# A change to a kernel

A Trainium2 kernel in raw Bass. Each change is traced through the code before it is run; then its result is given, and at the end why.

## The inputs

From the reference program:

~~~python
kernel_name = 'mk_prb_d1_jaxref_r8_b359a5'
~~~

The reference program's inputs, by name, type and shape:

~~~text
L0_attn_x: float32 [8, 512, 128]
L0_attn_in_proj_w: float32 [644, 128]
L0_attn_conv_w: float32 [384, 4]
L0_attn_conv_b: float32 [384]
L0_attn_dt_bias: float32 [4]
L0_attn_lambda_base: float32 [4, 32]
L0_attn_theta_base: float32 [4, 32]
L0_attn_theta_w1: float32 [128, 48]
L0_attn_theta_w2: float32 [48, 128]
L0_attn_viscosity_eta: float32 [4, 32]
L0_attn_D: float32 [4]
L0_attn_norm_w: float32 [256]
L0_attn_out_proj_w: float32 [128, 256]
L0_ffn_k0: bool [256, 512]
L0_ffn_k1: bool [512, 512]
L0_ffn_k2: bool [512, 128]
L0_ffn_s0: float32 []
L0_ffn_s1: float32 []
L0_ffn_s2: float32 []
~~~

## The kernel

This version passes the check below. Parts that the changes do not touch are left out, as marked.

~~~python
import math
from contextlib import ExitStack
import numpy as np
import concourse.bass as bass
from concourse import mybir
ALU = mybir.AluOpType
ACT = mybir.ActivationFunctionType
AX_X = mybir.AxisListType.X
F32 = mybir.dt.float32
F16 = mybir.dt.float16
U8 = mybir.dt.uint8
I32 = mybir.dt.int32
SEQS, T, D = 8, 512, 128
INNER, HEADS, HEAD, BLK = 256, 4, 64, 32
STATE = 2 * BLK
TAPS = 4
LORA = 48
HALF = 64
CH = 128
NCH = T // CH
MLP = 512
MT = MLP // 128
EPS = 1e-5
CLIP = math.pi / 2
XSCALE = 16.0
WSCALE = 256.0
PS = XSCALE * WSCALE
SUB = 64
XBUFS = 3
NSUB = T // SUB
LEVELS = [1, 2, 4, 8, 16, 32]
SAFE = 40.0
SPREAD = 0.999 * SAFE ** 2
MEAN = 1 / math.sqrt(INNER)
# ... lines 35 to 49 stand in the diff
def view(t, part, parts, offset, dims):
    pitch = t[:].ap[0][0]
    return bass.AP(t, part * pitch + offset, [[pitch, parts], *dims])
CONST_PARTS = {}
def constants():
    p = np.arange(128)
    parts = {}
    parts["ident"] = np.eye(128)
    s_, t_ = p[:, None], p[None, :]
    parts["causal"] = (s_ <= t_) * 1.0
    parts["restart"] = np.tile((np.arange(T) % SUB != 0) * 1.0, (128, 1))
    for m in LEVELS:
        t = np.array([a + m + i for a in range(0, CH, 2 * m) for i in range(m)])
        parts[f"level{m}"] = ((p[:, None] // (2 * m) == t[None, :] // (2 * m)) & (p[:, None] % (2 * m) < m)) * 1.0
    at = 0
    for name, a in parts.items():
        CONST_PARTS[name] = (at, at + a.shape[1])
        at += a.shape[1]
    return np.concatenate(list(parts.values()), 1).astype(np.float32)
CONSTANTS = constants()
class Signal:
    def __init__(self, ctx, nc, name, steps):
        self.sem = ctx.enter_context(nc.semaphore(name))
        self.steps = steps
    def at(self, n, step):
        return n * self.steps + step
    def done(self, n):
        return n * self.steps + self.steps
class Level(Signal):
    def at(self, n, step):
        return (n - SEQS) * self.steps + step
    def done(self, n):
        return (n - SEQS) * self.steps + self.steps
def build(nc, a, consts, out):
    ctx = ExitStack()
    with ctx:
        def sb(name, shape, dt=F32):
            return ctx.enter_context(nc.sbuf_tensor(name, shape, dt))
        def sem(name):
            return ctx.enter_context(nc.semaphore(name))
        def signal(name, steps):
            return Signal(ctx, nc, name, steps)
        bank = [ctx.enter_context(nc.psum_tensor(f"bank{i}", [128, 512], F32)) for i in range(8)]
        gbanks = {True: [bank[4], bank[5], bank[0], bank[1]], False: [bank[4 + h % 2] for h in range(HEADS)]}
        EMPTIED = (2, 3, 0, 1)
        const = sb("const", [128, CONSTANTS.shape[1]])
        def c_(name):
            lo, hi = CONST_PARTS[name]
            return const[:, lo:hi]
        ident = c_("ident")
        wdt = sb("wdt", [HEADS, D])
        wout = sb("wout", [128, INNER])
        cw = sb("cw", [128, 3, TAPS])
        conv_bias = sb("conv_bias", [128, INNER])
        cb_row = sb("cb_row", [1, INNER])
        cb_col = sb("cb_col", [128, 1])
        dtb = sb("dtb", [128, HEADS])
        skip = sb("skip", [128, HEADS])
        lam = sb("lam", [128, 1])
        base = sb("base", [128, 1])
        eta = sb("eta", [128, 1])
        normw = sb("normw", [128, 2])
# ... lines 112 to 114 left out
        k1u = sb("k1u", [128, MT, MLP], U8)
        k2u = sb("k2u", [128, MT, D], U8)
        s012 = sb("s012", [128, 3])
        XW = [sb(f"XW{k}", [128, TAPS, INNER], F16) for k in range(2)]
# ... lines 119 to 124 left out
        W1 = sb("W1", [128, MT, MLP], F16)
        W2 = sb("W2", [128, MT, D], F16)
        sign = sb("sign", [128, 3])
        negs = sb("negs", [128, 3])
        abss = sb("abss", [128, 3])
        w1s = sb("w1s", [128, 2])
        w0s = sb("w0s", [128, 1])
# ... lines 132 to 151 left out
        PAD = TAPS - 1
# ... lines 153 to 230 left out
        rows_in = sem("rows_and_lora_loaded")
        out_proj_in = sem("out_projection_loaded")
        mlp_in = sem("mlp_weights_loaded")
        late_in = sem("late_columns_loaded")
        x_in = [sem(f"x_loaded{p}") for p in range(XBUFS)]
        o_out = [sem(f"out_stored{p}") for p in range(2)]
        set_dve = sem("setup_vector")
        set_act = sem("setup_scalar")
# ... lines 239 to 265 left out
        s_conv = signal("bc_taps_summed", TAPS - 1)
# ... lines 267 to 272 left out
        a_dtb = signal("dt_repeated", 1)
# ... lines 274 to 305 left out
        t_h1 = signal("mlp1", MT)
# ... lines 307 to 323 left out
        row_loads = [
            (tw1[:], a["theta_w1"]),
            (cb_row[:], a["conv_b"][0:INNER].rearrange("(o c) -> o c", o=1)),
            (s012[:, 0:1], row_all(a["s0"], 1)),
            (s012[:, 1:2], row_all(a["s1"], 1)),
            (s012[:, 2:3], row_all(a["s2"], 1)),
# ... lines 330 to 335 left out
        mlp_loads = [
            (k0u[:], a["k0"].rearrange("(t p) f -> p t f", p=128)),
            (k1u[:], a["k1"].rearrange("(t p) f -> p t f", p=128)),
            (k2u[:], a["k2"].rearrange("(t p) f -> p t f", p=128)),
        ]
        late_loads = [
# ... lines 342 to 356 left out
        MLP_BANKS = [bank[4], bank[5], bank[4], bank[5]]
        MLP0_FIRST = [bank[4], bank[5], bank[2], bank[1]]
        MLP1_FIRST = [bank[5], bank[4], bank[0], bank[5]]
# ... lines 360 to 363 left out
        def mlp1_banks(n):
            return MLP1_FIRST if is_first(n) else MLP1_LAST if is_last(n) else MLP_BANKS
# ... lines 366 to 384 left out
        def _(sp):
# ... lines 386 to 408 left out
            with nc.allow_non_contiguous_dma("small columns of weights"):
# ... lines 410 to 417 left out
                for dst, src in late_loads:
                    sp.dma_start(dst, src).then_inc(late_in, 16)
# ... lines 420 to 449 left out
        def _(v):
            nd = [0]
            def setup(ins, linked=True):
                nd[0] += 1
                ins.then_inc(set_dve, 1)
                if linked:
                    v.wait_ge(set_dve, nd[0])
# ... lines 457 to 459 left out
            def chain(signal_, n):
                count = [0]
                def step(ins, linked=True, by=1):
                    count[0] += by
                    ins.then_inc(signal_.sem, by)
                    assert count[0] <= signal_.steps
# ... lines 466 to 482 left out
            def xn_low(n):
                v.wait_ge(a_xnT.sem, a_xnT.done(n))
                step = chain(s_xl, n)
                step(V.scalar_tensor_tensor(xl[:, PAD:], xn_bank(n)[:], XSCALE, xh[:, PAD:], ALU.mult, ALU.subtract), linked=False)
            def dt_input(n):
                v.wait_ge(t_dt.sem, t_dt.done(n))
                step = chain(s_dt, n)
                bias = view(dtb, 0, 128, 0, [[0, NCH], [1, HEADS]])
                step(V.scalar_tensor_tensor(dv[:], dt_in, 1.0 / PS, bias, ALU.mult, ALU.add), linked=False)
                step(V.scalar_tensor_tensor(dvs[:], dt_in, 1.0 / PS, bias, ALU.mult, ALU.add))
# ... lines 493 to 528 left out
            def phases(n, between=None, ahead_of_scan=None):
# ... lines 530 to 542 left out
                step(V.tensor_tensor(pend[:], ends, pint[:], ALU.subtract))
# ... lines 544 to 553 left out
                step(V.tensor_tensor(phl[:], phl[:], ph[:], ALU.subtract), linked=False)
                assert step.count[0] == PHASE_STEPS
            def exponents(n, fast, between=None, ahead_of_clip=None):
# ... lines 557 to 574 left out
                assert step.count[0] == s_ph.steps, step.count
# ... lines 576 to 632 left out
            def b_and_k_im(n):
# ... lines 634 to 637 left out
                other_half(step, Bim, (subs(Kim), br), (subs(Kre), bi), ALU.subtract, subs)
            def decayed_general(n, part):
# ... lines 640 to 646 left out
                dst, first, second, op = (
                    (X[:, 1, :], (cbre[:], pcs), (cbim[:], psn), ALU.subtract),
                    (X[:, 3, :], (cbre[:], psn), (cbim[:], pcs), ALU.add),
                    (Qre[:], (cres[:], ec[:]), (cims[:], es[:]), ALU.subtract),
# ... lines 651 to 656 left out
            def flag_raised():
# ... lines 658 to 660 left out
                V.tensor_scalar(above[:], top[:], 0.0, None, ALU.is_gt).then_inc(flag_top, 1)
# ... lines 662 to 729 left out
            def low_half(sig, high, lo, ready, n, f, banks):
                v.wait_ge(ready.sem, ready.at(n, f + 1))
                V.scalar_tensor_tensor(lo[:, f, :], banks[f][:], 0.0, high[:, f, :], ALU.max, ALU.subtract).then_inc(sig.sem, 1)
# ... lines 733 to 752 left out
            def pipelined(n, p, pq, stored, has_back, has_front, has_next):
                def masks():
                    for h in EMPTIED:
                        g_base(n - 1, True, h)
                def gates(slot):
                    gated(n - 1, pq)
                    h0_low(n, 0)
                    h0_low(n, 1)
                def low_tiles():
                    h0_low(n, 2)
                    h0_low(n, 3)
                if not has_front:
                    masks()
                    add_mlp(n - 1, (n - 1) % XBUFS)
                    states(n - 1)
                    flag_raised()
                    gated_by_halves(n - 1, pq)
                    mean_squares(n - 1)
                    final(n - 1, pq, stored)
                    return
                if not has_next:
                    masks()
                    thetas(n)
                    phases(n)
                    states(n - 1)
                    exponents(n, True)
                    gates(3)
                    decayed(n, 0)
                    low_tiles()
                    decayed(n, 1)
                    h1_low(n, 0)
                    mean_squares(n - 1)
                    b_times_rotated_im(n)
                    decayed(n, 2)
                    h1_low(n, 1)
                    b_and_k_im(n)
                    h1_low(n, 2)
                    final(n - 1, pq, stored, out_in_last)
                    h1_low(n, 3)
                    largest()
                    return
                early_layernorm(n + 1)
                masks()
                thetas(n)
                phases(n)
                states(n - 1)
                exponents(n, True, gates, low_tiles)
                xn_low(n + 1)
                decayed(n, 0)
                mean_squares(n - 1)
                h1_low(n, 0)
                decayed(n, 1)
                h1_low(n, 1)
                dt_input(n + 1)
                dt_steps(n + 1)
                final(n - 1, pq, stored)
                k_re_times_b(n)
                h1_low(n, 2)
                h1_low(n, 3)
                decayed(n, 2)
                bc_taps(n + 1)
                add_mlp(n, n % XBUFS)
# ... lines 815 to 823 stand in the diff
                h1_low(n, 0)
                decayed(n, 0)
                h1_low(n, 1)
                decayed(n, 1)
                setup(V.tensor_tensor(sffn[:], abss[:, 0:1], abss[:, 1:2], ALU.mult))
                setup(V.tensor_scalar(sffn[:], sffn[:], s012[:, 2:3], 16.0, ALU.mult, ALU.mult))
                assert nd[0] == SETUP, nd
                dt_input(n + 1)
                k_re_times_b(n)
                dt_steps(n + 1)
                h1_low(n, 2)
                decayed(n, 2)
                h1_low(n, 3)
                bc_taps(n + 1)
                add_mlp(n, n % XBUFS)
            setup(V.memset(xh[:, 0:PAD], 0.0))
            setup(V.memset(xl[:, 0:PAD], 0.0))
            setup(V.memset(minus_half[:], -0.5))
            setup(V.memset(halfpi[:], math.pi / 2))
            setup(V.memset(CB[:], 0.0))
            setup(V.memset(biasrow[:], PS / BIAS_SCALE))
            setup(V.memset(spread[:], -SPREAD))
            setup(V.memset(poff[:], 0.0))
            setup(V.memset(minus_one[:], -1.0))
            layernorm(0, 0, 16)
            v.wait_ge(in_proj_in, 16 * len(in_proj_loads))
            for k in range(TAPS):
                for t in range(2):
                    setup(V.tensor_scalar(scaled[:, 2 * k + t, :], win[:, 2 + t, :], cw[:, t, k:k + 1], None, ALU.mult), False)
            def pair(high, low, src, scale):
                setup(V.tensor_scalar(high, src, scale, None, ALU.mult))
                setup(V.scalar_tensor_tensor(low, src, scale, high, ALU.mult, ALU.subtract), False)
            def low(high, low_, src, made):
                v.wait_ge(set_act, made)
                setup(V.scalar_tensor_tensor(low_, src, WSCALE, high, ALU.mult, ALU.subtract), False)
# ... lines 859 to 864 stand in the diff
                    setup(V.tensor_tensor(w0d[:], k0u[:, 0, :], k0u[:, 1, :], ALU.subtract), False)
                low(XW[0][:, k, :], XW[1][:, k, :], tap_bank[k][:, 0:INNER], k + 1)
            low(DTW[0][:], DTW[1][:], bank[5][:, 0:HEADS], TAPS + 1)
            assert nd[0] == SETUP_DT, nd
            xn_low(0)
            v.wait_ge(rows_in, 16 * len(row_loads))
            for k in range(2):
                setup(V.memset(TW1[k][:, LORA:], 0.0), False)
            pair(TW1[0][:, 0:LORA], TW1[1][:, 0:LORA], tw1[:], WSCALE)
            assert nd[0] == SETUP_TW, nd
            dt_input(0)
            low(BCW[0][:], BCW[1][:], tap_bank[0][:, INNER:INNER + 128], TAPS + 2)
            assert nd[0] == SETUP_BC, nd
            pair(CB[0:1, :], CB[BLK:BLK + 1, :], cb_row[:], BIAS_SCALE)
            assert nd[0] == SETUP_ROWS, nd
# ... lines 880 to 894 stand in the diff
            first_turn(0)
            for i in range(SEQS // 2 - 1):
                pipelined(2 * i + 1, 1, 0, 16 * i + 1, True, True, True)
                pipelined(2 * i + 2, 0, 1, 16 * i + 1, True, True, True)
            last = SEQS // 2 - 1
            pipelined(SEQS - 1, 1, 0, 16 * last + 1, True, True, False)
            pipelined(SEQS, 0, 1, 16 * last + 1, True, False, False)
            flag = general_needed(v)
            with nc.If(flag > 0):
                with v.Fori(0, SEQS // 2) as i:
                    for p in range(2):
                        n = SEQS + 2 * i + p
                        layernorm(n, p, 16 * i + 16 * (SEQS // XBUFS + 1) + 16)
                        xn_low(n)
                        dt_input(n)
                        dt_steps(n)
                        bc_taps(n)
                        thetas(n)
                        x_times_dt(n, p)
                        phases(n)
                        for f in range(MT):
                            h0_low(n, f)
                        exponents(n, False)
                        k_exponents(n)
                        for f in range(MT):
                            h1_low(n, f)
                        for part in range(6):
                            decayed_general(n, part)
                        add_mlp(n, p, False)
                        for h in range(HEADS):
                            g_base(n, False, h)
                        step = chain(s_g[False], n)
                        step.count[0] = HEADS
                        step.link()
                        for k, m in enumerate(LEVELS):
                            level_arg(n, k, m)
                            level_mul(n, k, m)
                            level_take(n, k, m, step)
                        for c in range(NST[False]):
                            state_general(n, c)
                        gated(n, p)
                        mean_squares(n)
                        final(n, p, 16 * i + 16 * (SEQS // 2 + p) + 1)
                v.nop()
            with nc.Else():
                v.nop()
            v.nop()
        @block.scalar
        def _(act):
            A = nc.scalar
            with nc.allow_non_contiguous_dma("small columns of weights"):
                for dst, src in in_proj_loads:
                    act.dma_start(dst, src).then_inc(in_proj_in, 16)
                for dst, src in row_loads:
                    act.dma_start(dst, src).then_inc(rows_in, 16)
            act.wait_ge(set_dve, SETUP_MEMSETS)
            def step(sig, ins, by=1):
                ins.then_inc(sig.sem, by)
            def prepare(ins):
                ins.then_inc(set_act, 1)
            def normalised(n, buf):
                act.wait_ge(s_rstd.sem, s_rstd.done(n))
                for c in range(NCH):
                    step(a_xn, A.activation(xn[:, c, :], xtok[buf][:, c, :], ACT.Identity, bias=shift[:, c:c + 1],
                                            scale=rstd[:, c:c + 1]))
            def xn_t(n):
                act.wait_ge(t_T.sem, t_T.done(n))
                step(a_xnT, A.activation(xh[:, PAD:], xn_bank(n)[:], ACT.Copy, scale=XSCALE))
            def dt_exp(n):
                act.wait_ge(s_dt.sem, s_dt.at(n, 3))
                step(a_dte, A.activation(de[:], dneg[:], ACT.Exp))
            def tanh_lora(n):
                act.wait_ge(t_l1.sem, t_l1.done(n))
                step(a_tanh, A.activation(th1[:], bank[3][:, 0:T // 2], ACT.Tanh, scale=1 / PS))
            def silu_x(n, p, k):
# ... lines 970 to 973 left out
                step(a_silu, A.activation(x2s[p][:, 2 * half:2 * half + 2, :], bank[6 + half][:], ACT.Silu, scale=1 / PS))
            def x_bias(n, half):
                if not (isinstance(n, int) and n < 2):
                    act.wait_ge(s_gate.sem, s_gate.done(n - 2))
                step(a_bias, A.activation(bank[6 + half][:].rearrange("p (c e) -> p c e", e=INNER),
                                          view(conv_bias, 0, 128, 0, [[0, 2], [1, INNER]]), ACT.Copy, scale=PS))
            def x_bias_general(n):
                act.wait_ge(s_gate.sem, s_gate.done(n - 1))
                for half in (1, 0):
                    step(a_bias, A.activation(bank[6 + half][:].rearrange("p (c e) -> p c e", e=INNER),
                                              view(conv_bias, 0, 128, 0, [[0, 2], [1, INNER]]), ACT.Copy, scale=PS))
            def silu_bc(n, fast):
# ... lines 986 to 996 left out
                step(a_bc, A.activation(bc2[:], bcsum[:], ACT.Silu, bias=cb_col[:, 0:1], scale=1 / PS))
            def newest_tap(n):
                act.wait_ge(t_bc.sem, t_bc.done(n))
                step(a_tap, A.activation(bcsum[:], bank[2][:], ACT.Copy, scale=cw[:, 2, PAD:TAPS]))
            def dt_repeated(n):
                act.wait_ge(s_dt.sem, s_dt.done(n))
                step(a_dtb, A.copy(dtb32[:], view(dt, 0, 128, 0, [[1, NCH * HEADS], [0, BLK]])))
            def silu_z(n, p):
                act.wait_ge(t_z.sem, t_z.done(n))
                for half in range(2):
                    step(a_silu, A.activation(z2s[p][:, half, :], bank[6 + half][:], ACT.Silu, scale=1 / PS))
            def theta_input(n):
                act.wait_ge(t_l2.sem, t_l2.done(n))
                for lo, of in ((0, bank[3]), (T // 2, spread_bank(n))):
                    cols = slice(lo, lo + T // 2)
                    step(a_th, A.activation(tin[:, cols], of[:, cols], ACT.Identity, bias=base[:, 0:1]))
            def decay_rate(n):
                act.wait_ge(s_ph.sem, s_ph.at(n, 1))
                step(a_sq, A.activation(sq[:], theta[:], ACT.Square))
                act.wait_ge(a_sq.sem, a_sq.done(n))
                step(a_nl, A.activation(nl[:], sq[:], ACT.Identity, bias=neglam[:, 0:1], scale=negeta[:, 0:1]))
            def trig(n):
                act.wait_ge(s_ph.sem, s_ph.at(n, PHASE_STEPS))
                step(a_trig, A.activation(psn, phl[:], ACT.Sin, scale=TURN))
                step(a_abs, A.activation(pabs[:], phl[:], ACT.Abs))
                act.wait_ge(a_abs.sem, a_abs.done(n))
                step(a_trig, A.activation(pcs, pabs[:], ACT.Sin, scale=-TURN, bias=halfpi[:, 0:1]))
            def decay_up(n):
                act.wait_ge(s_ph.sem, s_ph.done(n))
                step(a_exp, A.activation(growth[:], cum3[:, 0, :], ACT.Exp, scale=-1.0))
            def decay_down(n):
                act.wait_ge(s_kq.sem, s_kq.at(n, 2))
                step(a_exp, A.activation(growth[:], cum3[:, 0, :], ACT.Exp))
            def range_checked(n):
                step(a_exp, A.activation(sq[:], cum3[:, 0, :], ACT.Square))
                act.wait_ge(a_exp.sem, a_exp.at(n, 3))
                step(a_exp, A.activation(sq[:], sq[:], ACT.Relu, bias=spread[:, 0:1], accum_out=beyond[:, n:n + 1]))
            def decays_general(n):
                act.wait_ge(s_tail.sem, s_tail.done(n))
                step(a_exp, A.activation(E[:], diff[:], ACT.Exp))
                step(a_exp, A.activation(E2[:], cum3[:, 0, :], ACT.Exp))
                step(a_exp, A.activation(aend[:], view(cum3, 0, 128, SUB - 1, [[SUB, NSUB]]), ACT.Exp), by=2)
            def level_exps(n):
                act.wait_ge(s_kqg.sem, s_kqg.done(n))
                for k in range(NL):
                    act.wait_ge(s_lvarg.sem, s_lvarg.at(n, k + 1))
                    step(a_lv, A.activation(E[:], arg[:], ACT.Exp))
            def mlp_high(sig, ready, hi, n, tiles=range(MT), banks=MLP_BANKS):
                for f in tiles:
                    act.wait_ge(ready.sem, ready.at(n, f + 1))
                    step(sig, A.activation(hi[:, f, :], banks[f][:], ACT.Relu))
            def kt_copies(n, fast):
                act.wait_ge(t_kt.sem, t_kt.at(n, 1))
                step(a_kt, A.copy(KT[:, 0:2, :, :], (bank[3] if is_last(n) else bank[0])[:]))
                act.wait_ge(t_kt.sem, t_kt.at(n, 2))
                if is_last(n):
                    step(a_kt, A.copy(KT[:, 2, :, :], bank[3][:, 0:256]))
                elif fast:
                    step(a_kt, A.copy(KT[:, 2, :, :], bank[1][:, 0:256]))
                else:
                    step(a_kt, A.copy(KT[:, 2:4, :, :], bank[1][:]))
            def squares(n):
                for half in range(2):
                    act.wait_ge(s_gate.sem, s_gate.at(n, 2 * half + 2 if is_last(n) else half + 3))
# ... lines 1061 to 1083 stand in the diff
                mlp_high(a_h1, t_h1, h1h, n, (1,), MLP1_FIRST)
                decay_down(n)
                mlp_high(a_h1, t_h1, h1h, n, (2,), MLP1_FIRST)
                dt_exp(n + 1)
                newest_tap(n + 1)
                range_checked(n)
                mlp_high(a_h1, t_h1, h1h, n, (3,), MLP1_FIRST)
                prepare(A.activation(W2[:], k2u[:], ACT.Identity, bias=minus_one[:, 0:1], scale=2.0))
                for h in range(HEADS):
                    prepare(A.activation(skip_eye[:, h, :], ident, ACT.Copy, scale=skip[:, h:h + 1]))
            def pipelined(n, p, has_back, has_front, has_next):
                if has_front:
                    silu_x(n, p, 0)
                    silu_x(n, p, 1)
                    tanh_lora(n)
                    dt_repeated(n)
                    theta_input(n)
                    silu_bc(n, True)
                    silu_z(n, p)
                if has_back:
                    kt_copies(n - 1, True)
                if has_front:
                    decay_rate(n)
                if has_next:
                    normalised(n + 1, (n + 1) % XBUFS)
                if has_front:
                    trig(n)
                if has_front and not has_next:
                    mlp_high(a_h0, t_h0, h0h, n, (0, 1), MLP0_LAST)
                    decay_up(n)
                    mlp_high(a_h0, t_h0, h0h, n, (2, 3), MLP0_LAST)
                    squares(n - 1)
                    decay_down(n)
                    mlp_high(a_h1, t_h1, h1h, n, (0,), MLP1_LAST)
                    range_checked(n)
                    mlp_high(a_h1, t_h1, h1h, n, (1, 2, 3), MLP1_LAST)
                    return
                if has_front:
                    mlp_high(a_h0, t_h0, h0h, n, (0, 1))
                if has_back:
                    squares(n - 1)
                if has_front:
                    mlp_high(a_h0, t_h0, h0h, n, (2, 3))
                if has_next:
                    xn_t(n + 1)
                if has_front:
                    decay_up(n)
                    mlp_high(a_h1, t_h1, h1h, n, (0,))
                if has_next:
                    x_bias(n + 1, 1)
                if has_front:
                    decay_down(n)
                    mlp_high(a_h1, t_h1, h1h, n, (1,))
                    range_checked(n)
                if has_next:
                    x_bias(n + 1, 0)
                    dt_exp(n + 1)
                    newest_tap(n + 1)
                if has_front:
                    mlp_high(a_h1, t_h1, h1h, n, (2, 3))
            def high(dst, src):
                prepare(A.activation(dst, src, ACT.Copy, scale=WSCALE))
            A.activation(table[:], halfpi[:], ACT.Exp)
            normalised(0, 0)
            act.wait_ge(set_pe, 1)
            for k in range(TAPS):
                high(XW[0][:, k, :], tap_bank[k][:, 0:INNER])
            high(DTW[0][:], bank[5][:, 0:HEADS])
            xn_t(0)
            act.wait_ge(set_dve, SETUP_SCALED + 1)
            high(BCW[0][:], tap_bank[0][:, INNER:INNER + 128])
            high(ZW[0][:], bank[4][:, 0:INNER])
            normalised(1, 1)
            dt_exp(0)
# ... lines 1158 to 1163 stand in the diff
            first_turn(0, 0)
            for i in range(SEQS // 2 - 1):
                pipelined(2 * i + 1, 1, True, True, True)
                pipelined(2 * i + 2, 0, True, True, True)
            pipelined(SEQS - 1, 1, True, True, False)
            pipelined(SEQS, 0, True, False, False)
            flag = general_needed(act)
            with nc.If(flag > 0):
                with act.Fori(0, SEQS // 2) as i:
                    for p in range(2):
                        n = SEQS + 2 * i + p
                        normalised(n, p)
                        xn_t(n)
                        dt_exp(n)
                        x_bias_general(n)
                        silu_x(n, p, 0)
                        silu_x(n, p, 1)
                        newest_tap(n)
                        silu_bc(n, False)
                        tanh_lora(n)
                        dt_repeated(n)
                        silu_z(n, p)
                        theta_input(n)
                        decay_rate(n)
                        trig(n)
                        mlp_high(a_h0, t_h0, h0h, n)
                        decays_general(n)
                        mlp_high(a_h1, t_h1, h1h, n)
                        kt_copies(n, False)
                        level_exps(n)
                        squares(n)
                act.nop()
            with nc.Else():
                act.nop()
            act.nop()
        @block.gpsimd
        def _(g):
            P = nc.gpsimd
            g.wait_ge(set_dve, SETUP_MEMSETS)
            def rstds(n):
                g.wait_ge(s_ln.sem, s_ln.done(n))
                P.tensor_tensor(rstd[:], vare[:], minus_half[:], ALU.pow).then_inc(s_rstd.sem, 1)
                g.wait_ge(s_rstd.sem, s_rstd.at(n, 1))
                P.tensor_tensor(shift[:], negmean[:], rstd[:], ALU.mult).then_inc(s_rstd.sem, 1)
            def x_times_dt(n, p):
                g.wait_ge(a_silu.sem, a_silu.at(n, 2))
                g.wait_ge(s_dt.sem, s_dt.done(n))
                P.tensor_tensor(xds[p][:].rearrange("p c (h e) -> p (c h) e", h=HEADS),
                                x2s[p][:].rearrange("p c (h e) -> p (c h) e", h=HEADS),
                                view(dt, 0, 128, 0, [[1, NCH * HEADS], [0, HEAD]]), ALU.mult).then_inc(s_xd.sem, 1)
            def rms_of(n):
                g.wait_ge(s_msq.sem, s_msq.done(n))
                P.tensor_tensor(rms[:], msq[:], minus_half[:], ALU.pow).then_inc(s_rms.sem, 1)
            def b_times_c(n):
                g.wait_ge(b_in.sem, b_in.done(n))
                g.wait_ge(ci_in.sem, ci_in.done(n))
                g.wait_ge(cr_in.sem, cr_in.done(n))
                for k, (dst, first, second, op) in enumerate((
                    (cbre, (bres, cres), (bims, cims), ALU.subtract),
                    (cbim, (bres, cims), (bims, cres), ALU.add),
                )):
                    P.tensor_tensor(btmp[0][:], first[0][:], first[1][:], ALU.mult).then_inc(s_cb.sem, 1)
                    P.tensor_tensor(btmp[1][:], second[0][:], second[1][:], ALU.mult).then_inc(s_cb.sem, 1)
                    g.wait_ge(s_cb.sem, s_cb.at(n, 3 * k + 2))
                    P.tensor_tensor(dst[:], btmp[0][:], btmp[1][:], op).then_inc(s_cb.sem, 1)
                    g.wait_ge(s_cb.sem, s_cb.at(n, 3 * k + 3))
            def turned(sig, n, re, im, left, half=False, other=None, later=(), between=None):
                (a, b), (c, d) = left
                for k, (dst, f1, f2, op) in enumerate(((re, c, d, ALU.subtract), (im, d, c, ALU.add))[:1 if half else 2]):
# ... lines 1233 to 1244 left out
            def first_u(n):
                g.wait_ge(b_in.sem, b_in.done(n))
                for k, (dst, f1, f2, op) in enumerate(((Ure, Rre, Rim, ALU.subtract), (Uim, Rim, Rre, ALU.add))):
# ... lines 1248 to 1264 left out
            def b_and_k(n, ready, part, half=False, other=None):
# ... lines 1266 to 1271 left out
                dst, (p1, f1), (p2, f2), op = (
                    (Bre, (Kre, br), (Kim, bi), ALU.add),
                    (Bim, (Kim, br), (Kre, bi), ALU.subtract),
# ... lines 1275 to 1282 left out
            def b_and_k_rest(n):
# ... lines 1284 to 1289 left out
                P.tensor_tensor(Bim[:], btmp[0][:], tmpb[:], ALU.subtract).then_inc(s_bk.sem, 2)
# ... lines 1291 to 1338 left out
        def _(pe):
# ... lines 1340 to 1342 left out
            for k in range(TAPS):
                pe.wait_ge(set_dve, SETUP_MEMSETS + 2 * k + 2)
# ... lines 1345 to 1388 left out
            def first_x_high(half):
                for c in (2 * half, 2 * half + 1):
                    for k in range(TAPS):
                        x_of(half, c, k, xh, XW[0], c % 2 == 0 and k == 0)
            def first_x_rest(half, chunks):
                for c in chunks:
                    for k in range(TAPS):
# ... lines 1396 to 1401 left out
            def x_part(n, half, part):
# ... lines 1403 to 1405 left out
                c, k = 2 * half + part // TAPS, part % TAPS
                for x, w in pairs(XW):
                    last = x_of(half, c, k, x, w)
                if part == 2 * TAPS - 1:
                    last.then_inc(t_x.sem, 1)
            def x_products(n, half):
                for part in range(2 * TAPS):
# ... lines 1413 to 1444 left out
            def mlp1(n, tiles, banks=MLP_BANKS):
                for f in tiles:
                    if f >= 2 and banks is MLP_BANKS:
                        pe.wait_ge(s_h1l.sem, s_h1l.at(n, f - 1))
                    for k in range(MT):
                        if f == 0:
                            pe.wait_ge(s_h0l.sem, s_h0l.at(n, max(k, 2) + 1))
                        w = W1[:, k, 128 * f:128 * f + 128]
                        M.matmul(banks[f][:], w, h0h[:, k, :], start=(k == 0), stop=False)
                        last = M.matmul(banks[f][:], w, h0l[:, k, :], start=False, stop=(k == MT - 1))
                    last.then_inc(t_h1.sem, 1)
# ... lines 1456 to 1562 left out
            def last_tail(b, p):
# ... lines 1564 to 1568 left out
                pe.wait_ge(s_h1l.sem, s_h1l.at(b, 2))
                mlp1(b, (3,), MLP1_LAST)
                pe.wait_ge(s_bk.sem, s_bk.done(b))
                pe.wait_ge(s_im.sem, s_im.done(0))
                for q in range(2 * NCH):
                    g_across(b, q // 2, q % 2)
                k_transposes((0, 1), bank[3])
                mlp_out(b)
                pe.wait_ge(a_kt.sem, a_kt.at(b, 1))
                k_transposes((2,), bank[3])
                pe.wait_ge(s_fin.sem, s_fin.done(b - 1))
                for c in range(NCH):
                    skipped(p, c, True)
                pe.wait_ge(a_kt.sem, a_kt.done(b))
                pe.wait_ge(s_g[True].sem, s_g[True].at(b, 1))
                pe.wait_ge(s_xd.sem, s_xd.done(b))
                new_states(p, states_in_tail)
                pe.wait_ge(s_most, 1)
                M.transpose(bank[3][0:1, 0:128], most[:], ident).then_inc(set_pe, 1)
                y_wait(b, True, b)
                for c in range(NCH):
                    within(p, c, False)
                for j in range(1, NCH):
                    last = from_state(b, True, j)
                last.then_inc(t_y.sem, 2)
                last_out_and_sums(b)
            def pipelined(n, p, has_back, has_front, has_next):
                b = n - 1
                if not has_front:
                    last_tail(b, 1 - p)
                    return
                if has_back:
                    if b:
                        pe.wait_ge(s_fin.sem, s_fin.at(b, 0))
                    if has_front:
                        pe.wait_ge(s_dt.sem, s_dt.done(n))
                    pe.wait_ge(s_kq.sem, s_kq.done(b))
                    for q in range(2 * NCH):
                        g_products(range(HEADS), gbanks[True], q // 2, q % 2, (K, T * (q % 2)), (U, T * (q % 2)), 0, CH, 1, CH)
                    pe.wait_ge(s_bk.sem, s_bk.done(b))
                    for q in range(2 * NCH):
                        g_across(b, q // 2, q % 2)
                if has_front and has_back:
                    lora2(n)
                    pe.wait_ge(s_mo.sem, s_mo.done(b))
                    z_products(n)
                    dt_spread(n)
                if has_back:
                    pe.wait_ge(s_g[True].sem, s_g[True].at(b, 2))
                    k_transposes((0, 1), bank[0])
                    k_transposes((2,), bank[1])
                    pe.wait_ge(a_silu.sem, a_silu.done(n))
                    for c in range(NCH):
                        skipped(1 - p, c, True)
                    pe.wait_ge(a_kt.sem, a_kt.done(b))
                    pe.wait_ge(s_xd.sem, s_xd.done(b))
                    pe.wait_ge(s_g[True].sem, s_g[True].at(b, 3))
                    new_states(1 - p)
                    y_wait(b, True, n)
                    for c in range(NCH):
                        within(1 - p, c, False)
                    for j in range(1, NCH):
# ... lines 1631 to 1649 stand in the diff
                    pe.wait_ge(s_h1l.sem, s_h1l.at(n, 1))
                    mlp1(n, (3,), MLP1_FIRST)
                    lora1(n + 1, True)
                    pe.wait_ge(set_act, SETUP_SCALARE)
                    mlp_out(n)
                    return
                if not has_next:
                    mlp0(n, (0, 1), MLP0_LAST)
                    pe.wait_ge(s_ph.sem, s_ph.at(n, PHASE_STEPS + 1))
                    mlp0(n, (2,), MLP0_LAST)
                    pe.wait_ge(s_gate.sem, s_gate.done(b))
                    mlp0(n, (3,), MLP0_LAST)
                    out_products(b, out_in_last)
                    mlp1(n, (0,), MLP1_LAST)
                    sums_of_squares(b, range(NCH))
                    mlp1(n, (1, 2), MLP1_LAST)
                    return
                if has_front:
                    mlp0(n, (0, 1))
                if has_back:
                    out_products(b)
                if has_front:
                    mlp0(n, (2, 3))
                if has_next:
                    xn_transposed(n + 1, True)
                if has_back:
                    sums_of_squares(b, (0, 1))
                if has_front:
                    mlp1(n, (0,))
                if has_back:
                    sums_of_squares(b, (2, 3))
                if has_front:
                    mlp1(n, (1,))
                    if has_next:
                        dt_products(n + 1)
                        x_products(n + 1, 1)
                        bc_products(n + 1)
                    mlp1(n, (2, 3))
                    if has_next:
                        x_products(n + 1, 0)
                        lora1(n + 1, True)
                    mlp_out(n)
            xn_transposed(0, True)
            pe.wait_ge(a_xnT.sem, a_xnT.done(0))
            pe.wait_ge(set_act, TAPS)
            first_x_high(0)
            pe.wait_ge(set_dve, SETUP_DT)
            dt_products(0)
            first_x_high(1)
            pe.wait_ge(set_dve, SETUP_TW)
            lora1(0, True)
            pe.wait_ge(set_dve, SETUP_BC)
            bc_products(0)
            pe.wait_ge(set_dve, SETUP_ROWS)
            first_x_rest(1, (0,))
            pe.wait_ge(late_in, 16 * len(late_loads))
            lora2(0)
            first_x_rest(1, (1,))
            first_x_rest(0, (0,))
            dt_spread(0)
            first_x_rest(0, (1,))
            pe.wait_ge(tables, 16)
# ... lines 1712 to 1718 left out
            with nc.If(flag > 0):
                with pe.Fori(0, SEQS // 2) as i:
                    for p in range(2):
# ... lines 1722 to 1732 left out
                        mlp1(n, range(MT))
# ... lines 1734 to 1794 left out
~~~

## The check

Each version is built for the chip and then run in the instruction-level simulator with its race detector on. The run must end, and the outputs must be finite and agree with the reference within bounds. A version can fail by a data race, a semaphore race, a deadlock, NaN or inf, wrong values, a read of memory that it has not written, or a refusal by the build. The simulator fills memory that was never written with NaN and refuses most reads of bytes that still belong to an earlier tile. The race detector takes semaphore waits and drains, with what follows from them, as order. Queue order serves between TensorE's matmuls and transposes, except in the row-tile case below; on another engine it does not order a compute instruction's write after an earlier compute instruction's read, whatever the distance. It also counts as data races, when nothing orders them, two engines on one PSUM bank and 32-partition quadrant, reads included; two matmuls from different row tiles of one tiling mode into one bank and quadrant; and two Pool instructions in which different Q7 cores both read or both write the same 16 partitions, the cores being counted from each operand's start partition. A wait on an engine's compute instruction covers its earlier compute instructions. Most reads of SBUF or PSUM bytes last written under another tensor's name are refused, padding included.

## Change 1, to the kernel above

~~~diff
--- before.py
+++ after.py
@@ -35,15 +35,16 @@
 ROUND = 1.5 * 2.0 ** 23
 SETUP_MEMSETS = 9
 SETUP_SCALED = SETUP_MEMSETS + 2 * TAPS
-SETUP_DT = SETUP_SCALED + TAPS + 2
+SETUP_SIGNS = SETUP_SCALED + 6
+SETUP_DT = SETUP_SIGNS + TAPS + 2
 SETUP_TW = SETUP_DT + 4
 SETUP_BC = SETUP_TW + 1
 SETUP_ROWS = SETUP_BC + 2
-SETUP_MLP = SETUP_ROWS + 8
-SETUP = SETUP_MLP + 4
+SETUP_ZW = SETUP_ROWS + 1
+SETUP = SETUP_ZW + 5
 BIAS_SCALE = 64.0
-SETUP_W0 = TAPS + 6
-SETUP_SCALARE = SETUP_W0 + 7
+SETUP_W0 = TAPS + 7
+SETUP_SCALARE = SETUP_W0 + 5
 TURN = 6.2831850
 PHASE_STEPS = 9
 ATANH = [0.3333333775017683, 0.19999444177874387, 0.14308298359344374, 0.10715370486704864, 0.12144778629667423]
@@ -815,9 +816,9 @@
             def first_turn(n):
                 thetas(n)
                 phases(n)
-                xn_low(n + 1)
                 for f in range(MT):
                     h0_low(n, f)
+                xn_low(n + 1)
                 rotated_im(n)
                 v.wait_ge(s_xl.sem, s_xl.done(n + 1))
                 exponents(n, True)
@@ -859,6 +860,14 @@
             assert nd[0] == SETUP_SCALED, nd
             v.wait_ge(s_rstd.sem, s_rstd.done(0))
             early_layernorm(1)
+            v.wait_ge(rows_in, 16 * len(row_loads))
+            setup(V.tensor_scalar(sign[:], s012[:], 0.0, None, ALU.is_gt))
+            setup(V.tensor_scalar(negs[:], s012[:], 0.0, None, ALU.is_lt))
+            setup(V.tensor_tensor(sign[:], sign[:], negs[:], ALU.subtract))
+            setup(V.tensor_scalar(w0s[:], sign[:, 0:1], 2.0 / XSCALE, None, ALU.mult), False)
+            setup(V.tensor_scalar(w1s[:, 0:1], sign[:, 1:2], 0.5, None, ALU.mult), False)
+            setup(V.tensor_scalar(w1s[:, 1:2], sign[:, 1:2], -0.25, None, ALU.mult), False)
+            assert nd[0] == SETUP_SIGNS, nd
             for k in range(TAPS):
                 if k == 2:
                     v.wait_ge(mlp_in, 16 * len(mlp_loads))
@@ -880,15 +889,9 @@
             dt_steps(0)
             bc_taps(0)
             low(ZW[0][:], ZW[1][:], bank[4][:, 0:INNER], TAPS + 3)
-            setup(V.tensor_scalar(sign[:], s012[:], 0.0, None, ALU.is_gt))
-            setup(V.tensor_scalar(negs[:], s012[:], 0.0, None, ALU.is_lt))
-            setup(V.tensor_tensor(sign[:], sign[:], negs[:], ALU.subtract))
-            setup(V.tensor_tensor(abss[:], sign[:], s012[:], ALU.mult))
-            setup(V.tensor_scalar(w0s[:], sign[:, 0:1], 2.0 / XSCALE, None, ALU.mult), False)
-            setup(V.tensor_scalar(w1s[:, 0:1], sign[:, 1:2], 0.5, None, ALU.mult), False)
-            setup(V.tensor_scalar(w1s[:, 1:2], sign[:, 1:2], -0.25, None, ALU.mult), False)
-            assert nd[0] == SETUP_MLP, nd
+            assert nd[0] == SETUP_ZW, nd
             v.wait_ge(late_in, 16 * len(late_loads))
+            setup(V.tensor_tensor(abss[:], sign[:], s012[:], ALU.mult), False)
             setup(V.tensor_scalar(neglam[:], lam[:], -1.0, None, ALU.mult), False)
             setup(V.tensor_scalar(negeta[:], eta[:], -1.0, None, ALU.mult))
             v.wait_ge(tables, 16)
@@ -1061,23 +1064,19 @@
                     step(a_gsq, A.activation(gsq[:, half, :], gT[:, half, :], ACT.Square, scale=MEAN))
             def first_turn(n, p):
                 silu_bc(n, True)
-                act.wait_ge(set_dve, SETUP_MLP)
-                act.wait_ge(late_in, 16 * len(late_loads))
+                act.wait_ge(set_dve, SETUP_ZW)
                 for h in range(2):
                     prepare(A.activation(OW[:, h, :], bank[4][:, 256 + 128 * h:384 + 128 * h], ACT.Copy, scale=normw[:, h:h + 1]))
                 prepare(A.activation(W0[:], w0d[:], ACT.Copy, scale=w0s[:, 0:1]))
                 silu_x(n, p, 0)
                 silu_x(n, p, 1)
                 mlp_high(a_h0, t_h0, h0h, n, range(MT), MLP0_FIRST)
+                trig(n)
                 silu_z(n, p)
                 xn_t(n + 1)
+                decay_rate(n)
                 act.wait_ge(a_silu.sem, a_silu.done(n))
                 x_bias(n + 1, 1)
-                trig(n)
-                for half in range(2):
-                    prepare(A.activation(W1[:, :, 256 * half:256 * half + 256], k1u[:, :, 256 * half:256 * half + 256], ACT.Identity,
-                                         bias=w1s[:, 1:2], scale=w1s[:, 0:1]))
-                decay_rate(n)
                 x_bias(n + 1, 0)
                 mlp_high(a_h1, t_h1, h1h, n, (0,), MLP1_FIRST)
                 decay_up(n)
@@ -1158,6 +1157,8 @@
             tanh_lora(0)
             newest_tap(0)
             act.wait_ge(mlp_in, 16 * len(mlp_loads))
+            act.wait_ge(set_dve, SETUP_SIGNS)
+            prepare(A.activation(W1[:], k1u[:], ACT.Identity, bias=w1s[:, 1:2], scale=w1s[:, 0:1]))
             act.wait_ge(late_in, 16 * len(late_loads))
             theta_input(0)
             dt_repeated(0)
@@ -1631,19 +1632,17 @@
                         last = from_state(b, True, j)
                     last.then_inc(t_y.sem, 2)
                 if has_front and not has_back:
-                    pe.wait_ge(set_dve, SETUP_MLP)
+                    pe.wait_ge(set_dve, SETUP_ZW)
                     pe.wait_ge(set_act, SETUP_W0)
                     mlp0(n, (0, 1), MLP0_FIRST)
                     pe.wait_ge(s_conv.sem, s_conv.done(n))
                     mlp0(n, (2, 3), MLP0_FIRST)
                     z_products(n)
                     xn_transposed(n + 1, True)
+                    mlp1(n, (0, 1), MLP1_FIRST)
                     x_products(n + 1, 1)
-                    pe.wait_ge(set_act, SETUP_W0 + 1)
-                    mlp1(n, (0, 1), MLP1_FIRST)
                     dt_products(n + 1)
                     bc_products(n + 1)
-                    pe.wait_ge(set_act, SETUP_W0 + 2)
                     pe.wait_ge(s_ph.sem, s_ph.at(n, PHASE_STEPS + 1))
                     mlp1(n, (2,), MLP1_FIRST)
                     x_products(n + 1, 0)
~~~

### Trace

1. The hunks in order.
 - Constants: SETUP_SIGNS is new, SETUP_ZW replaces SETUP_MLP, and SETUP_W0 and SETUP_SCALARE move (counts of `set_dve` and `set_act`).
 - Vector `first_turn`: `xn_low(n + 1)` moves behind the four `h0_low`.
 - Vector setup: six sign ops (sign, negs, w0s, w1s) move ahead of the tap loop, behind a `rows_in` wait.
 - Vector setup tail: those ops leave, and `abss` becomes an unlinked op after the `late_in` wait.
 - Scalar `first_turn`: waits SETUP_ZW, loses its `late_in` wait and two W1 halves; `trig` and `decay_rate` move.
 - Scalar setup: one whole W1 op is added after waits on `mlp_in` and SETUP_SIGNS.
 - TensorE first turn: waits are renamed, `mlp1(n, (0, 1), MLP1_FIRST)` (bank[5], bank[4]) moves ahead of `x_products(n + 1, 1)`, and two `set_act` waits go.

2. Vector count of `set_dve`. Nine memsets give 9; `for k in range(TAPS)` by `for t in range(2)` gives 17 = SETUP_SCALED. Six sign ops give 18 to 23 = SETUP_SIGNS. The tap loop has four `low` and one `w0d`, then the DTW `low`: 29 = SETUP_DT. Two memsets and a pair give 33, BCW 34, the cb pair 36, ZW 37 = SETUP_ZW. Then abss 38, neglam 39, negeta 40, sffn 41 and 42 = SETUP. All assertions hold.

3. Scalar count of `set_act`. XW gives 1 to 4, DTW 5, BCW 6, ZW 7, W1 8, OW 9 and 10, W0 11 = TAPS + 7. W2 and four skip_eye bring 16 = SETUP_SCALARE. The `low` calls wait for k + 1, 5, 6 and 7, all numbers issued before W1, so they still name the right ops.

4. The sign ops. Does anything read them before they are written? `sign` and `negs` are linked, the subtract is linked and waits for 20, and w0s and w1s read `sign` after that. `s012` is under `rows_in`, waited in full first. W1 waits for 23, which covers w1s; `W0` waits for 37, which covers w0s. `abss` reads `sign` after that linked wait, and the linked negeta waits for 40, which covers abss before sffn reads it. `rows_in` is fed by DMAs the scalar queue issues before any wait, so no cycle arises. This closes.

5. Other waits on `set_dve` that the diff leaves alone, now that numbers 18 to 23 mean other ops. TensorE waits for `SETUP_MEMSETS + 2 * k + 2`, at most 17, unchanged. The scalar queue has `act.wait_ge(set_dve, SETUP_SCALED + 1)`, which is 18, ahead of `high(BCW[0][:], tap_bank[0][:, INNER:INNER + 128])`.
 In the old program op 18 was `low(XW[0][:, 0, :], XW[1][:, 0, :], tap_bank[0][:, 0:INNER], 1)`, VectorE's read of tap_bank[0]. In the new program op 18 is `setup(V.tensor_scalar(sign[:], s012[:], 0.0, None, ALU.is_gt))`, and that `low` is op 24.

6. Does another line order the two reads of tap_bank[0]? ScalarE reads columns 256 to 383 and VectorE columns 0 to 255 of the same list element, on all 128 partitions. A PSUM tensor here is one bank of 512 fp32. The Trainium skill's PSUM page states that ScalarE and VectorE reads in the same bank and quadrant collide even at disjoint columns, and the check counts such a pair as a data race, reads included.
 - From ScalarE to VectorE: `low` for k = 0 waits for `set_act` 1, which is the first XW `high`, not BCW (number 6). The later waits, 2 to 6, come after that read.
 - From VectorE to ScalarE: the preceding scalar lines are the DMA issues, `act.wait_ge(set_dve, SETUP_MEMSETS)`, which is 9, the `table` activation, `normalised(0, 0)`, `act.wait_ge(set_pe, 1)`, the XW and DTW highs and `xn_t(0)`, which waits for `t_T.done(0)`, TensorE's transposes. Those transposes are issued by `xn_transposed(0, True)` at the head of the TensorE main sequence; `first_x_high`, which needs XW[0], comes behind. None of these depends on vector op 24.
 VectorE's next three sign ops and its `low` follow op 18 with nothing from BCW in between. So `low` k = 0 and the BCW copy are unordered in both directions. The removed meaning of op 18 was the order.

7. Could time keep them apart? Op 18 releases ScalarE while VectorE still has five small ops before op 24, so the BCW copy may run first. That would be timing, not order: no semaphore or drain expresses it. A race detector that takes only waits and drains as order reports the pair.

8. `ZW` high reads bank[4] behind the same wait. Whether any tap_bank is bank[4] stands in lines left out; the `low` ops for k = 1 to 3 were never ordered against it by op 18 either. That adds nothing to the finding.

9. TensorE first turn. `mlp1` f = 0 waits `s_h0l.at(n, 3)` for k = 0, and f = 0, k = 3 waits for 4. The bank[4] and bank[5] results of mlp0 were read by h0_low 0 and 1, so the overwrite is ordered. W1 is number 8 and `pe.wait_ge(set_act, SETUP_W0)` waits for 11, so W1 is written. Whether `xn_bank(n + 1)` shares bank[4] or bank[5] is in left-out lines; no verdict rests there.

10. Cycles in the first turn. `h0_low` needs only `a_h0` from scalar, issued before `trig`. `trig` needs s_ph at 9 from `phases`, issued before `h0_low`. `xn_low` needs `xn_t`, behind `silu_z`, which needs `z_products`; TensorE reaches those after mlp0 without needing xn_low. `rotated_im` comes after xn_low, and trig is already ahead. `decay_rate` needs s_ph at 1, met earlier, and its `nl` precedes `exponents`. No cycle appears. The dropped `late_in` wait is covered by the one ahead of `theta_input(0)`.

11. Weighing. Counts, writers and first-turn order close. The unchanged `SETUP_SCALED + 1` wait now names a sign op, leaving ScalarE and VectorE unordered on tap_bank[0] during setup, on every schedule as far as waits go. It sits early, before any output. The forecast is a data race reported as a PSUM bank conflict.

Verdict before the run: it fails with a data race (chance of passing: 5 in 100).

### Result

The version failed with a data race.

~~~text
PsumBankConflict: PSUM bank conflict (core 0): Activation READ(bank0) and the earlier DVE READ(bank0) both use PSUM bank 0, partitions 0-31, and nothing orders them: the earlier instruction is DVE instruction #48 and engine Activation is only synchronized with DVE instructions through #42.
Prior Instruction I-419 : DVE TensorScalarPtr wait:S[setup_scalar]>=1 out=[dt.float16@XW1_set:[[1024, 128], [1, 256]]] in=[dt.float32@bank0_set:[[512, 128], [1, 256]], 256, dt.float16@XW0_set:[[1024, 128], [1, 256]]] op0=AluOpType.mult reverse0=False op1=AluOpType.subtract reverse1=False apply_transpose=False is_tensor_scalar_addr=False is_scalar_tensor_tensor=True is_tensor_tensor_scan=False negate_second_output=False  update:S[setup_vector]++1
Current Instruction I-2757 : ACT Activation wait:S[setup_vector]>=18 out=[dt.float16@BCW0_set:[[128, 128], [1, 128]]] in=[dt.float32@bank0_set+256:[[512, 128], [1, 128]], 0, 256, 0] func=ActivationFunctionType.Copy  update:S[setup_scalar]++1
~~~

## Trying a fix

Steps 5 and 6 found this. VectorE instruction I-419 is `low` for k = 0, now `set_dve` 24; ScalarE I-2757 is the BCW `high`, still waiting for 18. Its wait must cover 24, which is `SETUP_SIGNS + 1`. No other printed wait keeps a shifted number.

~~~diff
--- before.py
+++ after.py
@@ -1150,5 +1150,5 @@
             high(DTW[0][:], bank[5][:, 0:HEADS])
             xn_t(0)
-            act.wait_ge(set_dve, SETUP_SCALED + 1)
+            act.wait_ge(set_dve, SETUP_SIGNS + 1)
             high(BCW[0][:], tap_bank[0][:, INNER:INNER + 128])
             high(ZW[0][:], bank[4][:, 0:INNER])
~~~

Waiting for 24 puts VectorE's read of tap_bank[0] before the BCW copy. Op 24 needs only `set_act` 1, given earlier, and `rows_in`, whose DMAs ScalarE issues before any wait, so no cycle appears. No count moves. The remaining risk is a second fault in the reordered first turn, chiefly if `xn_bank(n + 1)` shared bank[4] or bank[5]; the old order of `xn_low` before `h0_low` makes that unlikely. Chance of passing: 84 in 100.

The patched version passed the check.

The run confirms that the wait for 24 clears the conflict and that no second fault shows in the simulator; the patched version was not run on a chip. The patch cures the fault and keeps the whole change. It gives up the chance for the BCW copy to run beside the sign operations.

"Op 24 needs only `set_act` 1 ... and `rows_in`" is false: VectorE also waits for `in_proj_in` and `s_rstd` before it. The conclusion that no cycle appears stands, since the patched run ended. The remark on `xn_bank` guesses at left-out lines.

Moving the sign operations behind the first `low` would also leave number 18 on VectorE's read, but `SETUP_SIGNS` and the constants built on it would have to be recounted. That was not run.

## Why change 1 failed

The deciding rule is in the check and the Trainium skill's PSUM page: two engines on one bank and quadrant need order, reads and disjoint columns included. In the passing kernel the numbering was the protection: the increment that the scalar wait named was VectorE's tap read itself.

On a chip (not run) overlapping reads raise `PSUM_COLLISION` and mostly return wrong data. Whether they overlap depends on timing, since VectorE has five operations in between.

The trace in hindsight. The forecast before the first run was right, for the right cause. Step 5 decided it by recounting an unchanged wait.

Step 6 is false where it says "VectorE's next three sign ops and its `low` follow op 18": five operations follow, numbers 19 to 23, as step 7 counts. The conclusion stands.

The other counts recompute: 23, 29, 37 and 42 on `set_dve`, 11 and 16 on `set_act`.

The message settles that `tap_bank[0]` is bank 0. Steps 8 and 9 left `bank[4]` and `xn_bank` open because their lines are left out. The patched version passed, so no conflict arises there in the simulator, though the run does not name the banks.

To carry over. When counted operations are inserted ahead of others on one semaphore, recompute every unchanged wait on that semaphore, and name which instruction it now covers. Two engines' reads of one PSUM bank and quadrant need order too.
